# A change to a kernel

A Trainium2 kernel in Tile for eight cores. Each change is traced through the code before it is run; then its result is given, and at the end why.

## The inputs

From the reference program:

~~~python
kernel_name = 'mk_sandwich_d1_jaxref_r4_050e3d'
_drawn_inputs = setup_float32
def setup_float32(seed: int=0):
    np.random.seed(seed)
    _w = jnp.asarray
    def _L0_attn_setup():
        import jax, jax.numpy as jnp
        import numpy as np
        H = 1024
        D = H // 4
        key = jax.random.key(0)
        k1, k2, k3, k4, k5 = jax.random.split(key, 5)
        x = jax.random.normal(k1, (4, 1024, H), dtype=jnp.float32)
        s_in = 1.0 / np.sqrt(H)
        Wqkv = jax.random.normal(k2, (H, 3 * D), dtype=jnp.float32) * s_in
        bqkv = jax.random.normal(k3, (3 * D,), dtype=jnp.float32) * 0.01
        Wo = jax.random.normal(k4, (D, H), dtype=jnp.float32) * (1.0 / np.sqrt(D))
        bo = jax.random.normal(k5, (H,), dtype=jnp.float32) * 0.01
        return {'x': x, 'Wqkv': Wqkv, 'bqkv': bqkv, 'Wo': Wo, 'bo': bo}
    _L0_attn_in = _L0_attn_setup()
    def _L0_ffn_setup():
        import jax, jax.numpy as jnp
        import numpy as np
        D = 1024
        F = 2752
        B, S = (4, 512)
        key = jax.random.key(0)
        k_x, k_g, k_u, k_d = jax.random.split(key, 4)
        scale = 0.02
        return {'x': jax.random.normal(k_x, (B, S, D), dtype=jnp.float32), 'W_gate': jax.random.normal(k_g, (F, D), dtype=jnp.float32) * scale, 'W_up': jax.random.normal(k_u, (F, D), dtype=jnp.float32) * scale, 'W_down': jax.random.normal(k_d, (D, F), dtype=jnp.float32) * scale}
    _L0_ffn_in = _L0_ffn_setup()
    _d = {'L0_attn_x': _L0_attn_in['x'], 'L0_attn_Wqkv': _L0_attn_in['Wqkv'], 'L0_attn_bqkv': _L0_attn_in['bqkv'], 'L0_attn_Wo': _L0_attn_in['Wo'], 'L0_attn_bo': _L0_attn_in['bo'], 'L0_ffn_W_gate': _L0_ffn_in['W_gate'], 'L0_ffn_W_up': _L0_ffn_in['W_up'], 'L0_ffn_W_down': _L0_ffn_in['W_down']}
    _x0 = _d['L0_attn_x']
    _d['L0_attn_x'] = jax.random.normal(jax.random.fold_in(jax.random.key(0), 1), (1, 2048, 1024), dtype=_x0.dtype)
    del _x0
    return _d
def setup_float32(seed=0):
    import zlib
    import numpy as np
    out = dict(_drawn_inputs(seed))
    spreads = {}
    factors = {}
    for name, (base, spread) in spreads.items():
        noise = np.random.default_rng([zlib.crc32(name.encode()), seed]).standard_normal(out[name].shape)
        drawn = base * np.exp(spread * noise) if base else spread * noise
        out[name] = jnp.asarray(drawn.astype(out[name].dtype))
    for name, factor in factors.items():
        out[name] = (out[name] * factor).astype(out[name].dtype)
    return out
def setup_inputs():
    return {k: jnp.asarray(v).astype(jnp.bfloat16) for k, v in setup_float32(0).items()}
~~~

## The kernel

This version passes the check below.

~~~python
import contextlib
from concourse import mybir
from concourse.libnrt import get_dma_mask_from_physical, logical_to_physical_core_id
from concourse.libnrt import PhysicalAddress
from concourse.masks import make_identity
BF = mybir.dt.bfloat16
F32 = mybir.dt.float32
ACT = mybir.ActivationFunctionType
ALU = mybir.AluOpType
AX = mybir.AxisListType
CORES = ("core_a", "core_b", "hbm")
GROUP = [list(range(8))]
P = 128
NT = 22
C1 = 10
D1 = 11
EPS = 1e-5
OUT_ENGINES = 8
def input_shard_spec():
    return {
        "L0_attn_x": (None, CORES, None),
        "L0_ffn_W_gate": (None, CORES),
        "L0_ffn_W_up": (None, CORES),
        "L0_ffn_W_down": (CORES, None),
    }
def route_to_first(arm):
    first = arm.logical - arm.logical % 8
    dst = logical_to_physical_core_id(first, arm.node_id_4 & 1, trn_type="TRN2")
    mask = get_dma_mask_from_physical(arm.pa.phys, dst)
    taken = [e for e in range(16) if mask >> e & 1][-OUT_ENGINES:]
    assert len(taken) == OUT_ENGINES
    pa = PhysicalAddress.from_phys(dst, node_id=arm.node_id_4)
    return pa, sum(1 << e for e in taken)
def kernel(tc, ins, outs):
    nc = tc.nc
    out = outs[0]
    x_in = ins["L0_attn_x"]
    wqkv_in, bqkv_in = ins["L0_attn_Wqkv"], ins["L0_attn_bqkv"]
    wo_in, bo_in = ins["L0_attn_Wo"], ins["L0_attn_bo"]
    wg_in, wu_in, wd_in = ins["L0_ffn_W_gate"], ins["L0_ffn_W_up"], ins["L0_ffn_W_down"]
    ET = mybir.EngineType
    def after(inst, earlier, why):
        tc.add_manual_dep(inst.ins, earlier.ins.name,
                          mybir.DependencyInfo(mybir.DependencyClass.Sync, mybir.DependencyReason.DATA), reason=why)
    es = contextlib.ExitStack()
    with es:
        keep = es.enter_context(tc.sbuf_pool(name="keep", bufs=1))
        natp = es.enter_context(tc.sbuf_pool(name="natp", bufs=1))
        ps_s = es.enter_context(tc.psum_pool(name="ps_s", bufs=4))
        ps_t = es.enter_context(tc.psum_pool(name="ps_t", bufs=2))
        ps_a = es.enter_context(tc.psum_pool(name="ps_a", bufs=2))
        ev_g = keep.tile([P, 8, 2752], BF, name="ev_g")
        ev_u = keep.tile([P, 8, 2752], BF, name="ev_u")
        ev_d = keep.tile([P, 8, NT, P], BF, name="ev_d")
        ev_k = keep.tile([P, 8, 2, 256], BF, name="ev_k")
        ev_v = keep.tile([P, 8, 2, 256], BF, name="ev_v")
        wt1 = keep.tile([P, 2, D1 * P], BF, name="wt1")
        wt2 = keep.tile([P, 2, 1472], BF, name="wt2")
        nat2 = keep.tile([P, NT * P], BF, name="nat2")
        wo = keep.tile([P, 2, 1024], BF, name="wo")
        xb = keep.tile([P, 2, 1024], BF, name="xb")
        qt = keep.tile([P, 2, 256], BF, name="qt")
        vst = keep.tile([P, 2, 256], BF, name="vst")
        bo2 = keep.tile([2, 1024], BF, name="bo2")
        bv = keep.tile([P, 256], BF, name="bv")
        bqk_b = keep.tile([P, 4], BF, name="bqk_b")
        bqk = keep.tile([P, 4], F32, name="bqk")
        ident = keep.tile([P, P], BF, name="ident")
        mhalf = keep.tile([P, 1], F32, name="mhalf")
        stats = keep.tile([P, 2, 12], F32, name="stats")
        mv = keep.tile([P, 2, 3, 2], F32, name="mv")
        rs = keep.tile([P, 2, 3, 1], F32, name="rs")
        mx = keep.tile([P, 2, 7], F32, name="mx")
        sm = keep.tile([P, 2, 8], F32, name="sm")
        hl = keep.tile([P, 2, 2], BF, name="hl")
        nat0 = natp.tile([P, NT * P], BF, tag="n0", name="nat0")
        nat1 = natp.tile([P, NT * P], BF, tag="n1", name="nat1")
        xn = wt2[:, :, 0:1024]
        es.enter_context(tc.manual_schedule(engines={ET.PE, ET.Activation, ET.DVE, ET.Pool, ET.SP}))
        def flat(ap):
            return ap.rearrange("p a b -> p (a b)")
        def load_nat(dst, src, c):
            j0, j1 = (0, C1) if c == 0 else (C1, 21)
            done = nc.sync.dma_start(out=dst[:, j0 * P:j1 * P].rearrange("p (j d) -> p j d", j=j1 - j0),
                                     in_=src[0:2688, :].rearrange("(p j) d -> p j d", j=21)[:, j0:j1, :])
            if c == 1:
                nc.sync.dma_start(out=dst[0:64, 2688:2816], in_=src[2688:2752, :])
            return done
        def ln_finish(t, i, extra=None):
            if extra is None:
                nc.vector.tensor_scalar_add(stats[:, t, 2:3], stats[:, t, 2:3], 1024.0 * EPS)
            else:
                nc.vector.tensor_tensor(out=stats[:, t, 2:3], in0=stats[:, t, 2:3], in1=extra, op=ALU.add)
            nc.vector.bn_aggr(mv[:, t, i, :], stats[:, t, :])
            nc.gpsimd.tensor_tensor(out=rs[:, t, i, :], in0=mv[:, t, i, 1:2], in1=mhalf[:], op=ALU.pow)
        def ln_half(t, h, src):
            nc.vector.bn_stats(stats[:, t, 6 * h:6 * h + 6], src)
        def transpose8(dst, src_blocks, copies, pool=ps_t, tag="pt"):
            n = len(src_blocks) // len(copies)
            pt = pool.tile([P, 8, P], BF, tag=tag, name="pt")
            for j, s in enumerate(src_blocks):
                nc.tensor.transpose(pt[:, j, :], s, ident[:])
            for i, copy in enumerate(copies):
                copy(dst[:, i * n:(i + 1) * n, :], pt[:, i * n:(i + 1) * n, :])
        coll = tc.collective(
            replica_groups=GROUP, shared_outs=[ev_k[:], ev_v[:], ev_g[:], ev_u[:], ev_d[:]], sems=8)
        def bcast(i, dst, src):
            inc = cc.remote_dma_broadcast_einops(dst, src, remote_sem=cc.sems[i], repeat="R p f -> S p R f")
            cc.wait_inc(cc.sems[i], inc, acquire=[dst])
        with tc.sbuf_pool(name="early", bufs=1) as ep:
            wqkv = ep.tile([P, 8, 768], BF, name="wqkv")
            xnT = ep.tile([P, 8, 256], BF, name="xnT")
            kst = ep.tile([P, 2, 256], BF, name="kst")
            wq_src = wqkv_in.rearrange("(k p) f -> p k f", p=P)
            def load_w(c):
                nc.sync.dma_start(out=wqkv[:, :, c * 256:(c + 1) * 256], in_=wq_src[:, :, c * 256:(c + 1) * 256])
            for t in range(2):
                for eng, hs in ((nc.sync, slice(0, 512)), (nc.scalar, slice(512, 1024))):
                    eng.dma_start(out=xb[:, t, hs], in_=x_in[0, t * P:(t + 1) * P, hs])
            load_w(1)
            load_nat(nat0, wg_in, 0)
            load_w(0)
            load_w(2)
            load_nat(nat1, wu_in, 0)
            load_nat(nat0, wg_in, 1)
            wo_load = nc.sync.dma_start(out=wo[:], in_=wo_in.rearrange("(k p) c -> p k c", p=P))
            u2_load = load_nat(nat1, wu_in, 1)
            d_load = nc.sync.dma_start(out=nat2[:, 0:2752], in_=wd_in[:, :])
            nc.scalar.dma_start(out=bqk_b[:], in_=bqkv_in[0:512].rearrange("(k p) -> p k", p=P))
            nc.scalar.dma_start(out=bv[:], in_=bqkv_in[512:768].unsqueeze(0).broadcast_to([P, 256]))
            nc.scalar.dma_start(out=bo2[:], in_=bo_in[:].unsqueeze(0).broadcast_to([2, 1024]))
            nc.vector.memset(kst[:], 0.0)
            warm = ps_s.tile([P, 512], F32, tag="s", name="warm")
            def warm_up(n):
                for i in range(n):
                    nc.tensor.matmul(warm[:], lhsT=kst[:, 0, 0:P], rhs=flat(kst[:]), start=True, stop=True)
            warm_up(15)
            make_identity(nc, ident[:])
            nc.gpsimd.memset(mhalf[:], -0.5)
            cc = coll.__enter__()
            ln_half(0, 0, xb[:, 0, 0:512])
            ln_half(0, 1, xb[:, 0, 512:1024])
            ln_half(1, 0, xb[:, 1, 0:512])
            ln_finish(0, 0)
            ln_half(1, 1, xb[:, 1, 512:1024])
            ln_finish(1, 0)
            nc.gpsimd.tensor_copy(bqk[:], bqk_b[:])
            for t in range(2):
                nc.vector.tensor_scalar(out=xn[:, t, :], in0=xb[:, t, :], scalar1=mv[:, t, 0, 0:1],
                                        scalar2=rs[:, t, 0, :], op0=ALU.subtract, op1=ALU.mult)
            for t in range(2):
                transpose8(xnT[:, :, t * P:(t + 1) * P], [xn[:, t, k * P:(k + 1) * P] for k in range(8)],
                           [nc.vector.tensor_copy])
            def gu_part(slot, natt, c, copy, pool=ps_t, tag="pt"):
                lo, hi = (0, C1) if c == 0 else (C1, NT)
                for j0 in range(lo, hi, 8):
                    j1 = min(j0 + 8, hi)
                    pt = pool.tile([P, 8, P], BF, tag=tag, name="pt")
                    for j in range(j0, j1):
                        if j < 21:
                            nc.tensor.transpose(pt[:, j - j0, :], natt[:, j * P:(j + 1) * P], ident[:])
                        else:
                            nc.tensor.transpose(pt[:, j - j0, 0:64], natt[0:64, j * P:(j + 1) * P], ident[0:64, 0:64])
                    n = min(j1 * P, 2752) - j0 * P
                    done = copy(slot[:, (j0 - lo) * P:(j0 - lo) * P + n], flat(pt[:])[:, 0:n])
                return done
            def gu_send(slot, sem, ev, c):
                lo, hi = (0, C1) if c == 0 else (C1, NT)
                w = min(hi * P, 2752) - lo * P
                bcast(sem, ev[:, :, lo * P:lo * P + w], slot[:, 0:w])
            gu_part(wt1[:, 0, :], nat0, 0, nc.scalar.copy, ps_a, "acc")
            def proj_T(dst, col0, bias0, pool, tag):
                for dh in range(2):
                    ps = pool.tile([P, 256], F32, tag=tag, name="ps")
                    for k in range(8):
                        nc.tensor.matmul(ps[:], lhsT=wqkv[:, k, col0 + dh * P:col0 + (dh + 1) * P],
                                         rhs=xnT[:, k, :], start=(k == 0), stop=(k == 7))
                    last = nc.scalar.activation(dst[:, dh, :], ps[:], ACT.Identity,
                                                bias=bqk[:, bias0 + dh:bias0 + dh + 1])
                return last
            kdone = proj_T(kst, 256, 2, ps_s, "s")
            after(wo_load, kdone, "K first")
            bcast(0, ev_k[:].rearrange("p r a b -> p r (a b)"), flat(kst[:]))
            proj_T(qt, 0, 0, ps_s, "s")
            for t in range(2):
                vps = ps_a.tile([P, 256], F32, tag="acc", name="vps")
                for k in range(8):
                    nc.tensor.matmul(vps[:], lhsT=xnT[:, k, t * P:(t + 1) * P],
                                     rhs=wqkv[:, k, 512:768], start=(k == 0), stop=(k == 7))
                nc.vector.tensor_tensor(out=vst[:, t, :], in0=vps[:], in1=bv[:], op=ALU.add)
            bcast(1, ev_v[:].rearrange("p r a b -> p r (a b)"), flat(vst[:]))
            gu_send(wt1[:, 0, :], 2, ev_g, 0)
        lp = es.enter_context(tc.sbuf_pool(name="late", bufs=1, reuse_waits="tile"))
        prT = lp.tile([P, 16, P], BF, tag="prT", name="prT")
        oT = lp.tile([P, 2, P], BF, name="oT")
        denT = lp.tile([2, P], BF, name="denT")
        att = [None, None]
        x2 = [None, None]
        def one_bank():
            return ps_s.tile([P, 512], F32, tag="s", name="s")
        def scores(t, i):
            s = one_bank()
            for dh in range(2):
                nc.tensor.matmul(s[:], lhsT=qt[:, dh, t * P:(t + 1) * P], rhs=ev_k[:, 2 * i:2 * i + 2, dh, :],
                                 start=(dh == 0), stop=(dh == 1))
            return s
        def row_max(t, i, s):
            nc.vector.reduce_max(mx[:, t, i:i + 1], s[:], axis=AX.X)
            if i == 1:
                nc.vector.tensor_scalar(out=mx[:, t, 4:5], in0=mx[:, t, 0:1], scalar1=mx[:, t, 1:2],
                                        scalar2=-1.0 / 16.0, op0=ALU.max, op1=ALU.mult)
            elif i > 1:
                nc.vector.scalar_tensor_tensor(out=mx[:, t, 8 - i:9 - i], in0=mx[:, t, i:i + 1], scalar=-1.0 / 16.0,
                                               in1=mx[:, t, 4:5] if i == 2 else mx[:, t, 6:7],
                                               op0=ALU.mult, op1=ALU.min)
        def exps(t, c, s):
            pr = lp.tile([P, 1024], BF, tag="pr", bufs=2, name="pr")
            for b in range(2):
                i = 2 * c + b
                nc.scalar.activation(pr[:, b * 512:(b + 1) * 512], s[i][:], ACT.Exp, bias=mx[:, t, 4 + c:5 + c],
                                     scale=1.0 / 16.0, accum_out=sm[:, t, i:i + 1])
            return pr
        def rescale(t, pr):
            nc.vector.tensor_scalar_mul(pr[:], pr[:], sm[:, t, 4:5])
        def factor(t):
            nc.scalar.activation(sm[:, t, 4:5], mx[:, t, 4:5], ACT.Exp, bias=mx[:, t, 5:6], scale=-1.0)
        def filler(n, pool=ps_t, tag="pt"):
            pt = pool.tile([P, 512], F32, tag=tag, name="filler")
            for i in range(n):
                nc.tensor.matmul(pt[:], lhsT=qt[:, 0, 0:P], rhs=flat(qt[:]), start=True, stop=True)
        def prob_T(g, pr, copies, pool=ps_t, tag="pt"):
            transpose8(prT[:, 8 * g:8 * g + 8, :], [pr[:, j * P:(j + 1) * P] for j in range(8)], copies, pool, tag)
        def denominators(t):
            den, part = sm[:, t, 5:6], sm[:, t, 7:8]
            nc.vector.tensor_tensor(out=part, in0=sm[:, t, 2:3], in1=sm[:, t, 3:4], op=ALU.add)
            nc.vector.tensor_tensor(out=den, in0=sm[:, t, 0:1], in1=sm[:, t, 1:2], op=ALU.add)
            yield
            nc.vector.scalar_tensor_tensor(out=den, in0=den, scalar=sm[:, t, 4:5], in1=part,
                                           op0=ALU.mult, op1=ALU.add)
            yield
            nc.vector.tensor_copy(hl[:, t, 0:1], den)
            nc.vector.scalar_tensor_tensor(out=sm[:, t, 6:7], in0=den, scalar=1024.0 * EPS, in1=den,
                                           op0=ALU.mult, op1=ALU.mult)
            yield
            nc.vector.tensor_tensor(out=hl[:, t, 1:2], in0=den, in1=hl[:, t, 0:1], op=ALU.subtract)
            yield
        def den_row(t, copy, pool=ps_t, tag="pt"):
            dps = pool.tile([P, P], F32, tag=tag, name="dps")
            nc.tensor.matmul(dps[0:2, :], lhsT=hl[:, t, :], rhs=ident[:], start=True, stop=True)
            copy(denT[:], dps[0:2, :])
        def values(ops, copies):
            for dh in range(2):
                for kb in range(16):
                    nc.tensor.matmul(ops[dh], lhsT=ev_v[:, kb // 2, kb % 2, dh * P:(dh + 1) * P],
                                     rhs=prT[:, kb, :], start=(kb == 0), stop=(kb == 15))
            for dh in range(2):
                copies[dh](oT[:, dh, :], ops[dh])
        def project(z):
            for h in range(2):
                nc.tensor.matmul(z[h], lhsT=denT[:], rhs=bo2[:, h * 512:(h + 1) * 512], start=True, stop=False)
            for h in range(2):
                hs = slice(h * 512, (h + 1) * 512)
                for dh in range(2):
                    nc.tensor.matmul(z[h], lhsT=oT[:, dh, :], rhs=wo[:, dh, hs], start=False, stop=(dh == 1))
            return z
        def norm_steps(t, z):
            for h in range(2):
                ln_half(t, h, z[h])
            ln_finish(t, 1, extra=sm[:, t, 6:7])
            yield "normed"
            x2[t] = lp.tile([P, 1024], F32, name=f"x2_{t}")
            for h in range(2):
                hs = slice(h * 512, (h + 1) * 512)
                nc.vector.scalar_tensor_tensor(out=x2[t][:, hs], in0=z[h], scalar=rs[:, t, 1, :],
                                               in1=xb[:, t, hs], op0=ALU.mult, op1=ALU.add)
                yield "residual"
                ln_half(t, h, x2[t][:, hs])
                yield "moments"
            ln_finish(t, 2)
            yield "scaled"
            xn2 = lp.tile([P, 1024], BF, tag="pr", bufs=2, name="xn2")
            nc.vector.tensor_scalar(out=xn2[:], in0=x2[t][:], scalar1=mv[:, t, 2, 0:1],
                                    scalar2=rs[:, t, 2, :], op0=ALU.subtract, op1=ALU.mult)
            yield "applied"
            if t == 0:
                att[0] = lp.tile([P, 8, P], BF, name="xn2T0")
            else:
                att[1] = n1b[:, D1 * P:D1 * P + 1024].rearrange("p (k r) -> p k r", k=8)
            transpose8(att[t][:, :, :], [xn2[:, k * P:(k + 1) * P] for k in range(8)],
                       [nc.vector.tensor_copy, nc.scalar.copy])
            nc.vector.tensor_scalar(out=mx[:, t, 0:1], in0=mv[:, t, 1, 0:1], scalar1=rs[:, t, 1, :],
                                    scalar2=-1.0, op0=ALU.mult, op1=ALU.mult)
            nc.scalar.activation(x2[t][:], x2[t][:], ACT.Identity, bias=mx[:, t, 0:1])
            yield
        sA, prA, sB, prB = [], [], [], []
        for i in range(4):
            sA.append(scores(0, i))
            row_max(0, i, sA[i])
            if i == 3:
                factor(0)
            if i % 2:
                prA.append(exps(0, i // 2, sA))
        u1 = gu_part(wt1[:, 1, :], nat1, 0, nc.scalar.copy, ps_a, "acc")
        gu_send(wt1[:, 1, :], 3, ev_u, 0)
        after(u2_load, u1, "K, V first")
        filler(3)
        for i in range(2):
            sB.append(scores(1, i))
        rescale(0, prA[0])
        for g in range(2):
            prob_T(g, prA[g], [nc.vector.tensor_copy])
        for i in range(2, 4):
            sB.append(scores(1, i))
        den0, den1 = denominators(0), denominators(1)
        next(den0)
        row_max(1, 0, sB[0])
        next(den0)
        row_max(1, 1, sB[1])
        next(den0)
        next(den0)
        row_max(1, 2, sB[2])
        values([ps_a.tile([P, P], F32, tag="acc", name="ops")[:] for _ in range(2)],
               [nc.scalar.copy, nc.vector.tensor_copy])
        den_row(0, nc.vector.tensor_copy)
        prB.append(exps(1, 0, sB))
        row_max(1, 3, sB[3])
        factor(1)
        prB.append(exps(1, 1, sB))
        zA = project([ps_t.tile([P, 512], F32, tag="pt", name="z")[:] for _ in range(2)])
        chain0 = norm_steps(0, zA)
        next(chain0)
        rescale(1, prB[0])
        for g in range(2):
            prob_T(g, prB[g], [nc.scalar.copy], ps_a, "acc")
        for _ in den1:
            next(chain0)
        filler(2, ps_a, "acc")
        opsB = [one_bank()[:, 0:P] for _ in range(2)]
        values(opsB, [nc.scalar.copy, nc.scalar.copy])
        den_row(1, nc.scalar.copy, ps_a, "acc")
        zB = project([one_bank()[:] for _ in range(2)])
        chain1 = norm_steps(1, zB)
        for _ in chain0:
            pass
        gu_part(wt2[:, 0, :], nat0, 1, nc.scalar.copy)
        gu_send(wt2[:, 0, :], 4, ev_g, 1)
        ht = natp.tile([P, NT * P], BF, tag="n0", name="ht")
        n1b = natp.tile([P, NT * P], BF, tag="n1", name="n1b")
        def hid(t, j):
            return n1b[:, j * P:(j + 1) * P] if t == 1 and j < C1 else ht[:, j * P:(j + 1) * P]
        def gate_up(t, jp):
            gu = ps_a.tile([P, 4, P], F32, tag="acc", name="gu")
            for q, ev in ((0, ev_g), (2, ev_u)):
                for jj in range(2):
                    j = jp + jj
                    f0 = min(j * P, 2752 - P)
                    for k in range(8):
                        nc.tensor.matmul(gu[:, q + jj, :], lhsT=ev[:, k, f0:f0 + P],
                                         rhs=att[t][:, k, :], start=(k == 0), stop=(k == 7))
            th = lp.tile([P, 2, P], F32, tag="th", bufs=2, name="th")
            src = n1b if t == 1 and jp < C1 else ht
            dst = src[:, jp * P:(jp + 2) * P].rearrange("p (a b) -> p a b", b=P)
            nc.scalar.activation(th[:], gu[:, 0:2, :], ACT.Tanh, scale=0.5)
            nc.vector.scalar_tensor_tensor(out=th[:], in0=th[:], scalar=1.0, in1=gu[:, 0:2, :],
                                           op0=ALU.add, op1=ALU.mult)
            nc.vector.tensor_tensor(out=dst, in0=th[:], in1=gu[:, 2:4, :], op=ALU.mult)
        def d_part(c):
            lo, hi = (0, D1) if c == 0 else (D1, NT)
            if c == 1:
                nc.vector.memset(wt1[0:64, c, 10 * P:11 * P], 0.0)
            for j0 in range(lo, hi, 8):
                j1 = min(j0 + 8, hi)
                pt = ps_t.tile([P, 8, P], BF, tag="pt", name="pt")
                for j in range(j0, j1):
                    if j < 21:
                        src = nat2[:, 0:2688].rearrange("d (p j) -> d j p", j=21)[:, j, :]
                        nc.tensor.transpose(pt[:, j - j0, :], src, ident[:])
                    else:
                        nc.tensor.transpose(pt[:, j - j0, :], nat2[:, 2624:2752], ident[:])
                full = min(j1, 21) - j0
                nc.scalar.mul(wt1[:, c, (j0 - lo) * P:(j0 - lo + full) * P], flat(pt[:, 0:full, :]), 0.5)
                if j1 == NT:
                    nc.scalar.mul(wt1[64:P, c, 10 * P:11 * P], pt[64:P, full, :], 0.5)
            bcast(6 + c, ev_d[:, :, lo:hi, :].rearrange("p r t d -> p r (t d)"), wt1[:, c, :])
        def down(t):
            y = []
            for h in range(2):
                y.append(ps_s.tile([P, 512], F32, tag="s", name="y"))
                for j in range(NT):
                    nc.tensor.matmul(y[h][:], lhsT=hid(t, j),
                                     rhs=ev_d[:, 4 * h:4 * h + 4, j, :], start=(j == 0), stop=(j == NT - 1))
                ln_half(t, h, y[h][:])
            return y
        def finish_steps(t, y):
            ln_finish(t, 0)
            zy = lp.tile([P, 1024], F32, tag="prT", name="zy")
            nc.vector.tensor_scalar_mul(mx[:, t, 1:2], mv[:, t, 0, 0:1], -1.0)
            nc.vector.tensor_scalar(out=zy[:, 0:512], in0=y[0][:], scalar1=mv[:, t, 0, 0:1], scalar2=None,
                                    op0=ALU.subtract)
            nc.scalar.activation(zy[:, 512:1024], y[1][:], ACT.Identity, bias=mx[:, t, 1:2])
            yield
            yo = lp.tile([P, 1024], BF, tag="pr", bufs=2, name="yo")
            orow = out[0].rearrange("(r t p) d -> t p r d", r=8, t=2)[t]
            quarters = [slice(q * 256, (q + 1) * 256) for q in range(4)]
            for qs in quarters:
                nc.vector.scalar_tensor_tensor(out=yo[:, qs], in0=zy[:, qs], scalar=rs[:, t, 0, :],
                                               in1=x2[t][:, qs], op0=ALU.mult, op1=ALU.add)
            lands = [ev_k[:, :, 0, :], ev_k[:, :, 1, :], ev_v[:, :, 0, :], ev_v[:, :, 1, :]]
            with tc.collective(replica_groups=GROUP, shared_outs=[ev_k[:], ev_v[:]], sems=4,
                               alternate_barrier_sems=True) as co:
                for arm in tc.SwitchCoreId([ET.Pool], n=256):
                    pa, mask = route_to_first(arm)
                    rank = arm.logical % 8
                    for q, qs in enumerate(quarters):
                        co.remote_dma(lands[q][:, rank], yo[:, qs], remote_sem=co.sems[q],
                                      pid=pa.pnc, routing_id=pa.rid, dma_engine_mask=mask)
                    if rank == 0:
                        for q in range(4):
                            co.wait_inc(co.sems[q], 8 * OUT_ENGINES, acquire=[lands[q]])
            for q, qs in enumerate(quarters):
                nc.sync.dma_start(out=orow[:, :, qs], in_=lands[q])
            yield
        for jp in range(0, C1, 2):
            next(chain1, None)
            gate_up(0, jp)
            if jp == 6:
                gu_part(wt2[:, 1, :], nat1, 1, nc.scalar.copy)
                gu_send(wt2[:, 1, :], 5, ev_u, 1)
        for _ in chain1:
            pass
        for jp in range(0, C1, 2):
            gate_up(1, jp)
            if jp == 2:
                d_part(0)
            if jp == 6:
                d_part(1)
                coll.__exit__(None, None, None)
        for jp in range(C1, NT, 2):
            gate_up(0, jp)
        fin0 = finish_steps(0, down(0))
        for jp in range(C1, NT, 2):
            next(fin0, None)
            gate_up(1, jp)
        for _ in finish_steps(1, down(1)):
            pass
~~~

## The check

Each version is built for the chip and then run in the instruction-level simulator with its race detector on. The run must end, and the outputs must be finite and agree with the reference within bounds. A version can fail by a data race, a semaphore race, a deadlock, NaN or inf, wrong values, a read of memory that it has not written, or a refusal by the build. The simulator fills memory that was never written with NaN and refuses most reads of bytes that still belong to an earlier tile. Tile gives a tile its slot at its first write; tiles of one tag take their slots in the order in which the code first writes them, while other ready work may be reordered; a deadlock over slots is found when the kernel is built. The race detector takes semaphore waits and drains, with what follows from them, as order. Queue order serves between TensorE's matmuls and transposes, except in the row-tile case below; on another engine it does not order a compute instruction's write after an earlier compute instruction's read, whatever the distance. It also counts as data races, when nothing orders them, two engines on one PSUM bank and 32-partition quadrant, reads included; two matmuls from different row tiles of one tiling mode into one bank and quadrant; and two Pool instructions in which different Q7 cores both read or both write the same 16 partitions, the cores being counted from each operand's start partition. A wait on an engine's compute instruction covers its earlier compute instructions. Most reads of SBUF or PSUM bytes last written under another tensor's name are refused, padding included.

## Change 1, to the kernel above

~~~diff
--- before.py
+++ after.py
@@ -12,7 +12,7 @@
 GROUP = [list(range(8))]
 P = 128
 NT = 22
-C1 = 10
+CH = [0, 8, 14, 22]
 D1 = 11
 EPS = 1e-5
 OUT_ENGINES = 8
@@ -55,9 +55,8 @@
         ev_k = keep.tile([P, 8, 2, 256], BF, name="ev_k")
         ev_v = keep.tile([P, 8, 2, 256], BF, name="ev_v")
         wt1 = keep.tile([P, 2, D1 * P], BF, name="wt1")
-        wt2 = keep.tile([P, 2, 1472], BF, name="wt2")
+        wt2 = keep.tile([P, 2, D1 * P], BF, name="wt2")
         nat2 = keep.tile([P, NT * P], BF, name="nat2")
-        wo = keep.tile([P, 2, 1024], BF, name="wo")
         xb = keep.tile([P, 2, 1024], BF, name="xb")
         qt = keep.tile([P, 2, 256], BF, name="qt")
         vst = keep.tile([P, 2, 256], BF, name="vst")
@@ -73,28 +72,32 @@
         mx = keep.tile([P, 2, 7], F32, name="mx")
         sm = keep.tile([P, 2, 8], F32, name="sm")
         hl = keep.tile([P, 2, 2], BF, name="hl")
+        cv = keep.tile([P, 2, 4], F32, name="cv")
+        wo = natp.tile([P, 2, 1024], BF, tag="wo", name="wo")
         nat0 = natp.tile([P, NT * P], BF, tag="n0", name="nat0")
         nat1 = natp.tile([P, NT * P], BF, tag="n1", name="nat1")
         xn = wt2[:, :, 0:1024]
         es.enter_context(tc.manual_schedule(engines={ET.PE, ET.Activation, ET.DVE, ET.Pool, ET.SP}))
         def flat(ap):
             return ap.rearrange("p a b -> p (a b)")
-        def load_nat(dst, src, c):
-            j0, j1 = (0, C1) if c == 0 else (C1, 21)
-            done = nc.sync.dma_start(out=dst[:, j0 * P:j1 * P].rearrange("p (j d) -> p j d", j=j1 - j0),
+        def load_nat(dst, src, c, at=0):
+            j0, j1 = CH[c], min(CH[c + 1], 21)
+            done = nc.sync.dma_start(out=dst[:, (j0 - at) * P:(j1 - at) * P].rearrange("p (j d) -> p j d", j=j1 - j0),
                                      in_=src[0:2688, :].rearrange("(p j) d -> p j d", j=21)[:, j0:j1, :])
-            if c == 1:
-                nc.sync.dma_start(out=dst[0:64, 2688:2816], in_=src[2688:2752, :])
+            if c == 2:
+                nc.sync.dma_start(out=dst[0:64, (21 - at) * P:(22 - at) * P], in_=src[2688:2752, :])
             return done
-        def ln_finish(t, i, extra=None):
-            if extra is None:
+        def ln_half(t, h, src, eps=None):
+            nc.vector.bn_stats(stats[:, t, 6 * h:6 * h + 6], src)
+            if h == 0 and eps is None:
                 nc.vector.tensor_scalar_add(stats[:, t, 2:3], stats[:, t, 2:3], 1024.0 * EPS)
-            else:
-                nc.vector.tensor_tensor(out=stats[:, t, 2:3], in0=stats[:, t, 2:3], in1=extra, op=ALU.add)
+            elif h == 0:
+                nc.vector.tensor_tensor(out=stats[:, t, 2:3], in0=stats[:, t, 2:3], in1=eps, op=ALU.add)
+        def inv_sqrt(dst, src):
+            nc.gpsimd.tensor_tensor(out=dst, in0=src, in1=mhalf[:], op=ALU.pow)
+        def ln_finish(t, i):
             nc.vector.bn_aggr(mv[:, t, i, :], stats[:, t, :])
-            nc.gpsimd.tensor_tensor(out=rs[:, t, i, :], in0=mv[:, t, i, 1:2], in1=mhalf[:], op=ALU.pow)
-        def ln_half(t, h, src):
-            nc.vector.bn_stats(stats[:, t, 6 * h:6 * h + 6], src)
+            inv_sqrt(rs[:, t, i, :], mv[:, t, i, 1:2])
         def transpose8(dst, src_blocks, copies, pool=ps_t, tag="pt"):
             n = len(src_blocks) // len(copies)
             pt = pool.tile([P, 8, P], BF, tag=tag, name="pt")
@@ -103,7 +106,7 @@
             for i, copy in enumerate(copies):
                 copy(dst[:, i * n:(i + 1) * n, :], pt[:, i * n:(i + 1) * n, :])
         coll = tc.collective(
-            replica_groups=GROUP, shared_outs=[ev_k[:], ev_v[:], ev_g[:], ev_u[:], ev_d[:]], sems=8)
+            replica_groups=GROUP, shared_outs=[ev_k[:], ev_v[:], ev_g[:], ev_u[:], ev_d[:]], sems=10)
         def bcast(i, dst, src):
             inc = cc.remote_dma_broadcast_einops(dst, src, remote_sem=cc.sems[i], repeat="R p f -> S p R f")
             cc.wait_inc(cc.sems[i], inc, acquire=[dst])
@@ -123,9 +126,8 @@
             load_w(2)
             load_nat(nat1, wu_in, 0)
             load_nat(nat0, wg_in, 1)
+            load_nat(nat1, wu_in, 1)
             wo_load = nc.sync.dma_start(out=wo[:], in_=wo_in.rearrange("(k p) c -> p k c", p=P))
-            u2_load = load_nat(nat1, wu_in, 1)
-            d_load = nc.sync.dma_start(out=nat2[:, 0:2752], in_=wd_in[:, :])
             nc.scalar.dma_start(out=bqk_b[:], in_=bqkv_in[0:512].rearrange("(k p) -> p k", p=P))
             nc.scalar.dma_start(out=bv[:], in_=bqkv_in[512:768].unsqueeze(0).broadcast_to([P, 256]))
             nc.scalar.dma_start(out=bo2[:], in_=bo_in[:].unsqueeze(0).broadcast_to([2, 1024]))
@@ -151,21 +153,22 @@
             for t in range(2):
                 transpose8(xnT[:, :, t * P:(t + 1) * P], [xn[:, t, k * P:(k + 1) * P] for k in range(8)],
                            [nc.vector.tensor_copy])
-            def gu_part(slot, natt, c, copy, pool=ps_t, tag="pt"):
-                lo, hi = (0, C1) if c == 0 else (C1, NT)
+            def gu_part(slot, natt, c, copy, pool=ps_t, tag="pt", at=0):
+                lo, hi = CH[c], CH[c + 1]
                 for j0 in range(lo, hi, 8):
                     j1 = min(j0 + 8, hi)
                     pt = pool.tile([P, 8, P], BF, tag=tag, name="pt")
                     for j in range(j0, j1):
                         if j < 21:
-                            nc.tensor.transpose(pt[:, j - j0, :], natt[:, j * P:(j + 1) * P], ident[:])
+                            nc.tensor.transpose(pt[:, j - j0, :], natt[:, (j - at) * P:(j - at + 1) * P], ident[:])
                         else:
-                            nc.tensor.transpose(pt[:, j - j0, 0:64], natt[0:64, j * P:(j + 1) * P], ident[0:64, 0:64])
+                            nc.tensor.transpose(pt[:, j - j0, 0:64], natt[0:64, (j - at) * P:(j - at + 1) * P],
+                                                ident[0:64, 0:64])
                     n = min(j1 * P, 2752) - j0 * P
                     done = copy(slot[:, (j0 - lo) * P:(j0 - lo) * P + n], flat(pt[:])[:, 0:n])
                 return done
             def gu_send(slot, sem, ev, c):
-                lo, hi = (0, C1) if c == 0 else (C1, NT)
+                lo, hi = CH[c], CH[c + 1]
                 w = min(hi * P, 2752) - lo * P
                 bcast(sem, ev[:, :, lo * P:lo * P + w], slot[:, 0:w])
             gu_part(wt1[:, 0, :], nat0, 0, nc.scalar.copy, ps_a, "acc")
@@ -243,41 +246,59 @@
                                            op0=ALU.mult, op1=ALU.mult)
             yield
             nc.vector.tensor_tensor(out=hl[:, t, 1:2], in0=den, in1=hl[:, t, 0:1], op=ALU.subtract)
+            nc.vector.tensor_scalar_mul(part, sm[:, t, 6:7], -1.0 / 1024.0)
             yield
         def den_row(t, copy, pool=ps_t, tag="pt"):
             dps = pool.tile([P, P], F32, tag=tag, name="dps")
             nc.tensor.matmul(dps[0:2, :], lhsT=hl[:, t, :], rhs=ident[:], start=True, stop=True)
             copy(denT[:], dps[0:2, :])
-        def values(ops, copies):
+        def values(ops, copies, first=0, between=None):
             for dh in range(2):
-                for kb in range(16):
+                for i in range(16):
+                    kb = (first + i) % 16
+                    if between is not None and dh == 1 and i == 12:
+                        between()
                     nc.tensor.matmul(ops[dh], lhsT=ev_v[:, kb // 2, kb % 2, dh * P:(dh + 1) * P],
-                                     rhs=prT[:, kb, :], start=(kb == 0), stop=(kb == 15))
+                                     rhs=prT[:, kb, :], start=(i == 0), stop=(i == 15))
             for dh in range(2):
                 copies[dh](oT[:, dh, :], ops[dh])
         def project(z):
             for h in range(2):
-                nc.tensor.matmul(z[h], lhsT=denT[:], rhs=bo2[:, h * 512:(h + 1) * 512], start=True, stop=False)
-            for h in range(2):
                 hs = slice(h * 512, (h + 1) * 512)
+                nc.tensor.matmul(z[h], lhsT=denT[:], rhs=bo2[:, hs], start=True, stop=False)
                 for dh in range(2):
                     nc.tensor.matmul(z[h], lhsT=oT[:, dh, :], rhs=wo[:, dh, hs], start=False, stop=(dh == 1))
             return z
         def norm_steps(t, z):
+            x2[t] = lp.tile([P, 1024], F32, name=f"x2_{t}")
+            r1, mean1 = rs[:, t, 1, :], mv[:, t, 1, 0:1]
             for h in range(2):
-                ln_half(t, h, z[h])
-            ln_finish(t, 1, extra=sm[:, t, 6:7])
+                ln_half(t, h, z[h], eps=sm[:, t, 6:7])
+                yield "moments"
+            ln_finish(t, 1)
             yield "normed"
-            x2[t] = lp.tile([P, 1024], F32, name=f"x2_{t}")
             for h in range(2):
                 hs = slice(h * 512, (h + 1) * 512)
-                nc.vector.scalar_tensor_tensor(out=x2[t][:, hs], in0=z[h], scalar=rs[:, t, 1, :],
+                nc.vector.scalar_tensor_tensor(out=x2[t][:, hs], in0=z[h], scalar=mean1, in1=xb[:, t, hs],
+                                               op0=ALU.subtract, op1=ALU.mult, accum_out=cv[:, t, h:h + 1])
+                yield "products"
+            nc.vector.tensor_scalar(out=cv[:, t, 2:3], in0=cv[:, t, 0:1], scalar1=cv[:, t, 1:2],
+                                    scalar2=2.0 / 1024.0, op0=ALU.add, op1=ALU.mult)
+            nc.vector.tensor_scalar_add(cv[:, t, 3:4], mv[:, t, 0, 1:2], 1.0)
+            yield "cov"
+            nc.vector.scalar_tensor_tensor(out=cv[:, t, 2:3], in0=r1, scalar=sm[:, t, 7:8], in1=cv[:, t, 2:3],
+                                           op0=ALU.mult, op1=ALU.add)
+            nc.vector.scalar_tensor_tensor(out=mv[:, t, 2, 0:1], in0=mean1, scalar=r1, in1=mv[:, t, 0, 0:1],
+                                           op0=ALU.mult, op1=ALU.add)
+            yield "small"
+            nc.vector.scalar_tensor_tensor(out=mv[:, t, 2, 1:2], in0=cv[:, t, 2:3], scalar=r1, in1=cv[:, t, 3:4],
+                                           op0=ALU.mult, op1=ALU.add)
+            inv_sqrt(rs[:, t, 2, :], mv[:, t, 2, 1:2])
+            for h in range(2):
+                hs = slice(h * 512, (h + 1) * 512)
+                nc.vector.scalar_tensor_tensor(out=x2[t][:, hs], in0=z[h], scalar=r1,
                                                in1=xb[:, t, hs], op0=ALU.mult, op1=ALU.add)
                 yield "residual"
-                ln_half(t, h, x2[t][:, hs])
-                yield "moments"
-            ln_finish(t, 2)
-            yield "scaled"
             xn2 = lp.tile([P, 1024], BF, tag="pr", bufs=2, name="xn2")
             nc.vector.tensor_scalar(out=xn2[:], in0=x2[t][:], scalar1=mv[:, t, 2, 0:1],
                                     scalar2=rs[:, t, 2, :], op0=ALU.subtract, op1=ALU.mult)
@@ -285,13 +306,14 @@
             if t == 0:
                 att[0] = lp.tile([P, 8, P], BF, name="xn2T0")
             else:
-                att[1] = n1b[:, D1 * P:D1 * P + 1024].rearrange("p (k r) -> p k r", k=8)
+                att[1] = n1b[:, CH[2] * P:CH[2] * P + 1024].rearrange("p (k r) -> p k r", k=8)
             transpose8(att[t][:, :, :], [xn2[:, k * P:(k + 1) * P] for k in range(8)],
                        [nc.vector.tensor_copy, nc.scalar.copy])
             nc.vector.tensor_scalar(out=mx[:, t, 0:1], in0=mv[:, t, 1, 0:1], scalar1=rs[:, t, 1, :],
                                     scalar2=-1.0, op0=ALU.mult, op1=ALU.mult)
+            yield "transposed"
             nc.scalar.activation(x2[t][:], x2[t][:], ACT.Identity, bias=mx[:, t, 0:1])
-            yield
+            yield "shifted"
         sA, prA, sB, prB = [], [], [], []
         for i in range(4):
             sA.append(scores(0, i))
@@ -300,9 +322,8 @@
                 factor(0)
             if i % 2:
                 prA.append(exps(0, i // 2, sA))
-        u1 = gu_part(wt1[:, 1, :], nat1, 0, nc.scalar.copy, ps_a, "acc")
+        gu_part(wt1[:, 1, :], nat1, 0, nc.scalar.copy, ps_a, "acc")
         gu_send(wt1[:, 1, :], 3, ev_u, 0)
-        after(u2_load, u1, "K, V first")
         filler(3)
         for i in range(2):
             sB.append(scores(1, i))
@@ -318,36 +339,49 @@
         row_max(1, 1, sB[1])
         next(den0)
         next(den0)
+        values([ps_a.tile([P, P], F32, tag="acc", name="ops")[:] for _ in range(2)],
+               [nc.scalar.copy, nc.vector.tensor_copy], between=lambda: den_row(0, nc.vector.tensor_copy))
+        prB.append(exps(1, 0, sB))
         row_max(1, 2, sB[2])
-        values([ps_a.tile([P, P], F32, tag="acc", name="ops")[:] for _ in range(2)],
-               [nc.scalar.copy, nc.vector.tensor_copy])
-        den_row(0, nc.vector.tensor_copy)
-        prB.append(exps(1, 0, sB))
+        zA = project([ps_t.tile([P, 512], F32, tag="pt", name="z")[:] for _ in range(2)])
+        chain0, chain1 = norm_steps(0, zA), None
         row_max(1, 3, sB[3])
         factor(1)
         prB.append(exps(1, 1, sB))
-        zA = project([ps_t.tile([P, 512], F32, tag="pt", name="z")[:] for _ in range(2)])
-        chain0 = norm_steps(0, zA)
-        next(chain0)
+        def run(chain, to):
+            while next(chain, to) != to:
+                pass
+        run(chain0, "normed")
+        gu_part(wt2[:, 0, :], nat0, 1, nc.scalar.copy, ps_a, "acc")
+        prob_T(1, prB[1], [nc.scalar.copy], ps_a, "acc")
         rescale(1, prB[0])
-        for g in range(2):
-            prob_T(g, prB[g], [nc.scalar.copy], ps_a, "acc")
-        for _ in den1:
-            next(chain0)
-        filler(2, ps_a, "acc")
+        prob_T(0, prB[0], [nc.scalar.copy], ps_a, "acc")
+        gu_send(wt2[:, 0, :], 5 - 1, ev_g, 1)
+        next(den1)
+        run(chain0, "products")
+        next(den1)
+        run(chain0, "products")
+        next(den1)
+        run(chain0, "cov")
+        next(den1)
+        run(chain0, "residual")
+        gu_part(wt2[:, 1, :], nat1, 1, nc.scalar.copy, ps_a, "acc")
         opsB = [one_bank()[:, 0:P] for _ in range(2)]
-        values(opsB, [nc.scalar.copy, nc.scalar.copy])
+        values(opsB, [nc.scalar.copy, nc.scalar.copy], first=8)
         den_row(1, nc.scalar.copy, ps_a, "acc")
         zB = project([one_bank()[:] for _ in range(2)])
         chain1 = norm_steps(1, zB)
-        for _ in chain0:
-            pass
-        gu_part(wt2[:, 0, :], nat0, 1, nc.scalar.copy)
-        gu_send(wt2[:, 0, :], 4, ev_g, 1)
+        last = natp.tile([P, 2, 1024], BF, tag="wo", name="last")
+        natc = [last[:, i, :] for i in range(2)]
+        load_nat(natc[0], wg_in, 2, at=CH[2])
+        load_nat(natc[1], wu_in, 2, at=CH[2])
+        nc.sync.dma_start(out=nat2[:, 0:2752], in_=wd_in[:, :])
+        run(chain0, "transposed")
+        gu_send(wt2[:, 1, :], 5, ev_u, 1)
         ht = natp.tile([P, NT * P], BF, tag="n0", name="ht")
         n1b = natp.tile([P, NT * P], BF, tag="n1", name="n1b")
         def hid(t, j):
-            return n1b[:, j * P:(j + 1) * P] if t == 1 and j < C1 else ht[:, j * P:(j + 1) * P]
+            return n1b[:, j * P:(j + 1) * P] if t == 1 and j < CH[2] else ht[:, j * P:(j + 1) * P]
         def gate_up(t, jp):
             gu = ps_a.tile([P, 4, P], F32, tag="acc", name="gu")
             for q, ev in ((0, ev_g), (2, ev_u)):
@@ -358,7 +392,7 @@
                         nc.tensor.matmul(gu[:, q + jj, :], lhsT=ev[:, k, f0:f0 + P],
                                          rhs=att[t][:, k, :], start=(k == 0), stop=(k == 7))
             th = lp.tile([P, 2, P], F32, tag="th", bufs=2, name="th")
-            src = n1b if t == 1 and jp < C1 else ht
+            src = n1b if t == 1 and jp < CH[2] else ht
             dst = src[:, jp * P:(jp + 2) * P].rearrange("p (a b) -> p a b", b=P)
             nc.scalar.activation(th[:], gu[:, 0:2, :], ACT.Tanh, scale=0.5)
             nc.vector.scalar_tensor_tensor(out=th[:], in0=th[:], scalar=1.0, in1=gu[:, 0:2, :],
@@ -367,7 +401,7 @@
         def d_part(c):
             lo, hi = (0, D1) if c == 0 else (D1, NT)
             if c == 1:
-                nc.vector.memset(wt1[0:64, c, 10 * P:11 * P], 0.0)
+                nc.vector.memset(wt2[0:64, c, 10 * P:11 * P], 0.0)
             for j0 in range(lo, hi, 8):
                 j1 = min(j0 + 8, hi)
                 pt = ps_t.tile([P, 8, P], BF, tag="pt", name="pt")
@@ -378,10 +412,10 @@
                     else:
                         nc.tensor.transpose(pt[:, j - j0, :], nat2[:, 2624:2752], ident[:])
                 full = min(j1, 21) - j0
-                nc.scalar.mul(wt1[:, c, (j0 - lo) * P:(j0 - lo + full) * P], flat(pt[:, 0:full, :]), 0.5)
+                nc.scalar.mul(wt2[:, c, (j0 - lo) * P:(j0 - lo + full) * P], flat(pt[:, 0:full, :]), 0.5)
                 if j1 == NT:
-                    nc.scalar.mul(wt1[64:P, c, 10 * P:11 * P], pt[64:P, full, :], 0.5)
-            bcast(6 + c, ev_d[:, :, lo:hi, :].rearrange("p r t d -> p r (t d)"), wt1[:, c, :])
+                    nc.scalar.mul(wt2[64:P, c, 10 * P:11 * P], pt[64:P, full, :], 0.5)
+            bcast(8 + c, ev_d[:, :, lo:hi, :].rearrange("p r t d -> p r (t d)"), wt2[:, c, :])
         def down(t):
             y = []
             for h in range(2):
@@ -395,51 +429,62 @@
             ln_finish(t, 0)
             zy = lp.tile([P, 1024], F32, tag="prT", name="zy")
             nc.vector.tensor_scalar_mul(mx[:, t, 1:2], mv[:, t, 0, 0:1], -1.0)
-            nc.vector.tensor_scalar(out=zy[:, 0:512], in0=y[0][:], scalar1=mv[:, t, 0, 0:1], scalar2=None,
-                                    op0=ALU.subtract)
+            quarters = [slice(q * 256, (q + 1) * 256) for q in range(4)]
+            for qs in quarters[:2]:
+                nc.vector.tensor_scalar(out=zy[:, qs], in0=y[0][:, qs], scalar1=mv[:, t, 0, 0:1], scalar2=None,
+                                        op0=ALU.subtract)
             nc.scalar.activation(zy[:, 512:1024], y[1][:], ACT.Identity, bias=mx[:, t, 1:2])
             yield
             yo = lp.tile([P, 1024], BF, tag="pr", bufs=2, name="yo")
             orow = out[0].rearrange("(r t p) d -> t p r d", r=8, t=2)[t]
-            quarters = [slice(q * 256, (q + 1) * 256) for q in range(4)]
             for qs in quarters:
                 nc.vector.scalar_tensor_tensor(out=yo[:, qs], in0=zy[:, qs], scalar=rs[:, t, 0, :],
                                                in1=x2[t][:, qs], op0=ALU.mult, op1=ALU.add)
             lands = [ev_k[:, :, 0, :], ev_k[:, :, 1, :], ev_v[:, :, 0, :], ev_v[:, :, 1, :]]
-            with tc.collective(replica_groups=GROUP, shared_outs=[ev_k[:], ev_v[:]], sems=4,
+            parts = [(0, 0, 64), (0, 64, P), (1, 0, P), (2, 0, P), (3, 0, P)]
+            with tc.collective(replica_groups=GROUP, shared_outs=[ev_k[:], ev_v[:]], sems=len(parts),
                                alternate_barrier_sems=True) as co:
                 for arm in tc.SwitchCoreId([ET.Pool], n=256):
                     pa, mask = route_to_first(arm)
                     rank = arm.logical % 8
-                    for q, qs in enumerate(quarters):
-                        co.remote_dma(lands[q][:, rank], yo[:, qs], remote_sem=co.sems[q],
+                    for i, (q, p0, p1) in enumerate(parts):
+                        co.remote_dma(lands[q][p0:p1, rank], yo[p0:p1, quarters[q]], remote_sem=co.sems[i],
                                       pid=pa.pnc, routing_id=pa.rid, dma_engine_mask=mask)
                     if rank == 0:
-                        for q in range(4):
-                            co.wait_inc(co.sems[q], 8 * OUT_ENGINES, acquire=[lands[q]])
-            for q, qs in enumerate(quarters):
-                nc.sync.dma_start(out=orow[:, :, qs], in_=lands[q])
-            yield
-        for jp in range(0, C1, 2):
-            next(chain1, None)
-            gate_up(0, jp)
-            if jp == 6:
-                gu_part(wt2[:, 1, :], nat1, 1, nc.scalar.copy)
-                gu_send(wt2[:, 1, :], 5, ev_u, 1)
-        for _ in chain1:
-            pass
-        for jp in range(0, C1, 2):
-            gate_up(1, jp)
-            if jp == 2:
-                d_part(0)
-            if jp == 6:
-                d_part(1)
-                coll.__exit__(None, None, None)
-        for jp in range(C1, NT, 2):
-            gate_up(0, jp)
+                        for i, (q, p0, p1) in enumerate(parts):
+                            co.wait_inc(co.sems[i], 8 * OUT_ENGINES, acquire=[lands[q][p0:p1]])
+            for q, p0, p1 in parts:
+                nc.sync.dma_start(out=orow[p0:p1, :, quarters[q]], in_=lands[q][p0:p1])
+            yield
+        def gate_up_chunk(t, c, between=()):
+            between = list(between)
+            for jp in range(CH[c], CH[c + 1], 2):
+                gate_up(t, jp)
+                if between:
+                    between.pop(0)()
+            for rest in between:
+                rest()
+        def steps(chain, n):
+            def go():
+                for _ in range(n):
+                    next(chain, None)
+            return go
+        def third_g():
+            gu_part(wt1[:, 0, :], natc[0], 2, nc.scalar.copy, at=CH[2])
+            gu_send(wt1[:, 0, :], 6, ev_g, 2)
+        def third_u():
+            gu_part(wt1[:, 1, :], natc[1], 2, nc.scalar.copy, at=CH[2])
+            gu_send(wt1[:, 1, :], 7, ev_u, 2)
+        steps(chain1, 3)()
+        gate_up_chunk(0, 0, [steps(chain1, 4), steps(chain1, 3), steps(chain1, 1), steps(chain1, 1)])
+        steps(chain0, 9)()
+        gate_up_chunk(1, 0, [third_g, third_u, steps(chain1, 9)])
+        gate_up_chunk(0, 1, [lambda: d_part(0)])
+        gate_up_chunk(1, 1, [lambda: d_part(1)])
+        coll.__exit__(None, None, None)
+        gate_up_chunk(0, 2)
         fin0 = finish_steps(0, down(0))
-        for jp in range(C1, NT, 2):
-            next(fin0, None)
-            gate_up(1, jp)
+        next(fin0)
+        gate_up_chunk(1, 2, [steps(fin0, 1), steps(fin0, 9)])
         for _ in finish_steps(1, down(1)):
             pass
~~~

### Trace

1. Hunks in order.
 - `C1` becomes `CH = [0, 8, 14, 22]`, three chunks.
 - `wt2` shrinks from 1472 to `D1 * P` = 1408 columns.
 - `wo` moves from `keep` to `natp` tag "wo". `cv` [P,2,4] F32 is new.
 - `load_nat` and `gu_part` gain `at`. `ln_half` takes `eps`. `ln_finish` loses `extra`. `inv_sqrt` is new.
 - `sems=10`. The early u load moves before `wo`; `d_load` leaves; `after(u2_load, ...)` is dropped.
 - `denominators` writes `part`. `values` gains `first` and `between`. `project` is reordered.
 - `norm_steps` computes the third statistics from a covariance.
 - The main sequence is reordered; `last` takes tag "wo"; `nat2` is loaded late.
 - `d_part` stages in `wt2`, semaphores 8 and 9. `finish_steps` sends five parts.
 - The tail loops are rewritten.

2. Chunk geometry. Chunk 0 is j 0..7, 1024 columns; chunk 1 is 8..13, 768; chunk 2 is 14..21, width 2752-1792 = 960. Sends cover 0:1024, 1024:1792, 1792:2752, which tile `ev_g` exactly. In `load_nat` c=2, j0=14, j1=21, destination (0..7)*128 = 0:896, and the remainder goes to rows 0:64, columns 896:1024. `natc[i]` has 1024 columns, so it fits. `gu_part` c=2 reads (j-14)*128 for j=14..20 and `natt[0:64, 896:1024]` for 21. The rows read are the rows written. n = 2752-1792 = 960, within 8*128.
 In `gate_up`, j=21 gives f0 = 2624, the overlapping window, unchanged. Hidden index pairs with `nat2[:, 2624:2752]`, with the lower 64 rows zeroed in `wt2[0:64, c, 1280:1408]`. That matches.

3. Space. `wt2` loses 2*64*2 = 256 bytes; `cv` adds 32. `wo` and `last` are both [P,2,1024] BF in one slot of 4096 bytes. The total is smaller or equal. The `late` pool tile list is the same.

4. Can `last` be first written while `wo` is still read? The readers of `wo` are `project(zA)` and `project(zB)`. `last` is created after `zB = project(...)`, and its first write is the load on SP. The release of `wo` depends on all its accessors, which precede on PE; the SP queue waits. Later SP instructions are the two loads, `nat2`, then output stores. PE does not need SP before zB: the wo load came early. No cycle here. `wo_load` follows `kdone` through `after`; SP ahead of it has the u part 1 load, which depends on nothing. Then SP waits for `kdone`, on PE and ACT, needing wqkv loaded earlier. Closed.

5. Tag n0/n1: `ht` takes `nat0`'s slot, whose last reader is `gu_part(wt2[:, 0, :], nat0, 1...)`, and `n1b` takes `nat1`'s, last read by `gu_part(wt2[:, 1, :], nat1, 1...)`. Both come before `ht` is traced. `att[1]` uses `n1b` columns 14*128 = 1792 to 2816, exactly NT*P. `hid(1, j)` for j<14 uses n1b 0:1792; j≥14 uses `ht`. No overlap. For t=1, j≥14 `ht` columns 14..21 must follow `down(0)`, which reads ht 14..21: `fin0 = finish_steps(0, down(0))` precedes `gate_up_chunk(1, 2)`. Columns 0..13 of ht hold t=0. Good. `att[1]` is read until `gate_up_chunk(1,2)`; nothing overwrites it.
 The closure `norm_steps` refers to `n1b`, assigned before chain1 reaches that line. chain1 starts being advanced at `steps(chain1, 3)()`. Closed.

6. `xn = wt2[:, :, 0:1024]` is read by xnT transposes, later overwritten by `gu_part(wt2[:,0,:], nat0, 1)`. Tracked. xn index [t, k*P] is within 1408.

7. PSUM slots. ps_t (2), ps_a (2), ps_s (4), each one bank. ps_s: warm, then proj ps (4), then sA 4, sB 4, opsB 2, zB 2, y. At sB[2], slots released by exps of sA. At `opsB`, the prior sB[0..1] were read by exps(1,0). zB needs sB[2], sB[3], read by exps(1,1), traced earlier. opsB 0 and 1 take the older slots. Closed.
 ps_t: prA's transposes used pt; zA takes both ps_t slots via `project` before chain0. z is read by chain0 to "residual" twice. Any ps_t request between zA and the final zA read? `gu_part(wt2[:,0])` uses ps_a; `prob_T` ps_a; `den_row(1, ..., ps_a)`; `gu_part(wt2[:,1])` ps_a; then chain0 runs on to transposed, whose `transpose8` uses ps_t after both residuals. chain0 order: z[0] slot read last by residual 0. Closed.
 `den_row(0, ...)` inside `values` via `between`: pool ps_t. At that time ps_t holds prA's transposes; one slot for dps, then two z. The third in rotation is fine: dps is copied by DVE before z[1] or z[0]. DVE order: after `next(den0)` twice, the copy of dps comes before the copy of ops[1]. ops copies: scalar for dh 0, vector for dh 1. The dps copy waits for the den matmul, which is traced before kb 12 of dh 1. PE proceeds to finish. Closed.

8. Does the interleaved den matmul break the accumulation? dps is its own bank, so its `start=True` clears another bank's bits. ops[1]'s group is in its own slot. PSUM page: the zero region is the one bank. Closed. In `project`, each z[h] is a separate bank. Closed.

9. The `hl` read: den_row(0) needs den0's fourth step. den0 is advanced: next 1 (part, den), 2, 3 (hl 0), 4 (hl 1 and `part`). Four calls appear: two before row_max(1,1), two after. Good. den1 likewise has four `next(den1)`, before `den_row(1)`. den1 step 1 needs sm[1,0..3] from both exps: traced. Step 2 needs sm[1,4] from `factor(1)`: traced.
 `part` is sm 7:8; step 4 sets sm7 = -(1024*EPS*den²)/1024 = -EPS*den². Reads of part in step 2 are earlier. sm6 stays as 1024 EPS den².

10. Rescaling. `rescale(0, prA[0])` and `rescale(1, prB[0])` use sm4. prob_T(1, prB[1]) before prob_T(0): g picks the prT half, and `values(first=8)` starts at kb 8. All 16 kb are covered with start at i=0, stop at i=15. prT WAR against values(0) is tracked.

11. The "pr" tag, bufs 2: order prA0, prA1, prB0, prB1, xn2(0), xn2(1), yo0, yo1. xn2(0)'s first write follows chain0's second residual; prB0's reader, prob_T(0), is traced earlier. prB1's reader, prob_T(1), is traced earlier too. Closed.
 `prT` shared with `zy`: zy's first write follows down(0); prT [16*128*2 = 4096] and zy 4096. prT's readers end at values B. zy(1) waits zy(0) readers, fin0's yo. fin0 must be finished earlier: `steps(fin0,1)` at the first gap emits yo and the collective. `next(fin0)` emits zy. Closed.

12. Do the statistics agree? mean of z is mv[t,1,0]; var1 includes eps·den² (the addition of 1024·EPS·den² to stats slot 2, the count·variance of even elements: bn_aggr divides by 1024). So r1 = 1/sqrt(var+EPS den²). x2 unshifted = z·r1 + x. Shifted x2 = (z-mean)r1 + x. var(x2) = r1²·var(z) + 2 r1 cov + var(x). `mv[t,1,1]` includes eps; r1²·(V) = 1 where V = var+EPS den²; so r1² var = 1 - r1² EPS den². cv3 = mv[t,0,1] + 1, where mv[t,0,1] includes EPS: var(x)+EPS+1. cv2 = r1·(-EPS den²) + 2cov; then mv[2,1] = cv2·r1 + cv3. Correct with EPS. cov = sum((z-mean)·x)/1024: factor 2/1024 present. mv[2,0] = mean1·r1 + mean(x): mean of the unshifted residual. xn2 uses the unshifted x2, since the shift comes after transposition. Correct.
 Is mv[t,0] still the first statistic? `finish_steps`' ln_finish(t,0) comes after down; `ln_finish(0,0)` in fin0. chain0/1 are done by then. Good.
 x2 holds scratch products first, then is overwritten by the residual; same engine DVE WAW, ordered by the traced dependency.

13. `accum_out` on `scalar_tensor_tensor`: op1 is mult. The question is whether accum reduces by add. The SBUF and Vector pages describe an accumulator output; whether the accumulate operation is a sum here is a builder detail the Trainium skill does not say. The formula needs a sum and has no separate reduce operand; a default sum is the natural meaning. One PSUM input, one SBUF: legal. Precision: F32 output.

14. `ln_half` now adds eps after h==0 only. For y in `down`, `ln_half(t, h, y)` adds 1024·EPS, and x likewise. In the early part ln_half(0,0), (0,1), (1,0) then finish. Good. Eps is added to stats[2], then ln_half h=1 writes 6:12. No overlap. For t=0 norm with `eps=sm6`: sm6 written at den0 step 3. For t=1, sm6 at den1 step 3: before chain1.

15. Run the chain0 yields. `run(chain0, "normed")` emits moments, moments, normed. `run "products"` twice, `"cov"`, then `run "residual"`: emits small first (next returns "small", not equal), then residual h=0. sm7 (part) is used in "small": den0 finished. Then `run "transposed"`: residual h=1, applied, transposed. `steps(chain0, 9)` emits the shift. If `next(chain, to)` exhausted it would return `to`; no infinite loop.
 chain1: steps 3 = moments, moments, normed; 4 = products, products, cov, small; 3 = residual, residual, applied; 1 = transposed; 1 = shifted. chunk 0 has jp 0,2,4,6: four slots. Then att[1] is set before `gate_up_chunk(1, 0)`. Good.

16. PSUM during chain1: zB in ps_s, next ps_s use is y. gate_up uses ps_a. transposes use ps_t. Closed.

17. Staging reuse. `third_g` writes wt1[:,0,:] after send sem 2; the send's read is tracked as a DMA read. wt1 part 1: send sem 3. `d_part` writes wt2[:,c], after sends 4 and 5. `gu_send(wt2[:, 1, :], 5, ev_u, 1)` comes well after its fill. Widths: 960 and 1408 fit. Semaphores 0..9 are each used once: 0 K, 1 V, 2 g0, 3 u0, 4 g1, 5 u1, 6 g2, 7 u2, 8 and 9 d. `sems=10` covers them.
 Queue order on Pool: does a send block a `inv_sqrt` needed for it? Send 4 waits for gu_part wt2[0], then its wait_inc sits on Pool or the consumer; the code does not show which. inv_sqrt for chain0's third follows send 4 in trace, and the first `ln_finish(0,1)` pow precedes it. Peers reach send 4 without needing anything after it. No cycle.

18. `d_part(0)` runs in `gate_up_chunk(0, 1)`, reading `nat2` loaded by SP after the `last` loads. SP waits for zB, finished. `coll.__exit__` follows d_part(1) and third_u's send. `gate_up_chunk(0, 2)` reads ev_g/ev_u chunk 2, acquired earlier in `third_g`.

19. The final collective. Five parts; `lands[q][p0:p1, rank]` for p 0:64 and 64:128. Both halves use distinct semaphores, each raised by 8 senders × 8 engines. Is a 64-partition copy on 8 engines still raising 8? The constant `OUT_ENGINES` counts mask engines; 64 divides by 8, as 128 does. The wait covers exact bytes. The stores read `lands[q][p0:p1]` into `orow[p0:p1]`. `sems=len(parts)` is 5. Two collectives with alternating barriers, the second traced after the first. `next(fin0)` then `steps(fin0,1)` emits it once; `steps(fin0, 9)` ends with default None. Reuse of ev_k lands by t=1 is ordered by the SP store at rank 0 and the collective entry, the same shape with more parts. Alternate barrier semaphores number two uses. The total of semaphores is 10 then 5; the printed code does not give the limit.

20. zy quarters: y[0][:, 0:256] and 256:512 on DVE; ACT reads y[1], a different bank. z reads in chain: DVE only. ps `pt` in `transpose8` for xn2: copies by DVE and ACT of halves of one bank; these must be serialised, and the Tile layer tracks same-bank pairs. Unchanged.

21. Weighing. Arithmetic, slots, staging and semaphores all close. The riskiest new access is the load into `last` over `wo`, closed by its place after `zB = project(...)`. Residual doubts are the accumulator's operation in `accum_out=cv[:, t, h:h + 1]` and the five-way final send. The forecast is a pass.

Verdict before the run: it passes the check (chance of passing: 75 in 100).

### Result

The version passed the check.

## Why change 1 passed

A near version deadlocked:

~~~text
concourse.bass_interp.DeadlockException: Deadlock detected!
Tile ht_574 (needed by I-618, InstTensorTensor from kernel.py::398) is waiting for a slot of tag 'n0' of pool 'natp' (bufs=1); all of that tag's slots are held by nat0_134.
Tile gu_668 (needed by I-669, InstMatmult from kernel.py::390) is waiting for a slot of tag 'acc' of pool 'ps_a' (bufs=2); all of that tag's slots are held by gu_582, gu_625.
If the tiles on a line above must be live at the same time, raise bufs= for their tag or give some of them another tag.
Core 0, ins I-619, InstTensorScalarPtr from kernel.py::284 deadlocked waiting for instruction I-618, InstTensorTensor from kernel.py::398 to start in instruction I-619
[cut]
~~~

From that version to this one (the hunks that bear on the fault; 5 others are left out):

~~~diff
--- before.py
+++ after.py
@@ -75,4 +74,5 @@
         hl = keep.tile([P, 2, 2], BF, name="hl")
         cv = keep.tile([P, 2, 4], F32, name="cv")
+        wo = natp.tile([P, 2, 1024], BF, tag="wo", name="wo")
         nat0 = natp.tile([P, NT * P], BF, tag="n0", name="nat0")
         nat1 = natp.tile([P, NT * P], BF, tag="n1", name="nat1")
@@ -129,7 +129,4 @@
             load_nat(nat1, wu_in, 1)
             wo_load = nc.sync.dma_start(out=wo[:], in_=wo_in.rearrange("(k p) c -> p k c", p=P))
-            late_load = load_nat(nat0, wg_in, 2)
-            load_nat(nat1, wu_in, 2)
-            d_load = nc.sync.dma_start(out=nat2[:, 0:2752], in_=wd_in[:, :])
             nc.scalar.dma_start(out=bqk_b[:], in_=bqkv_in[0:512].rearrange("(k p) -> p k", p=P))
             nc.scalar.dma_start(out=bv[:], in_=bqkv_in[512:768].unsqueeze(0).broadcast_to([P, 256]))
@@ -375,4 +372,9 @@
         zB = project([one_bank()[:] for _ in range(2)])
         chain1 = norm_steps(1, zB)
+        last = natp.tile([P, 2, 1024], BF, tag="wo", name="last")
+        natc = [last[:, i, :] for i in range(2)]
+        load_nat(natc[0], wg_in, 2, at=CH[2])
+        load_nat(natc[1], wu_in, 2, at=CH[2])
+        nc.sync.dma_start(out=nat2[:, 0:2752], in_=wd_in[:, :])
         run(chain0, "transposed")
         gu_send(wt2[:, 1, :], 5, ev_u, 1)
@@ -469,8 +471,8 @@
             return go
         def third_g():
-            gu_part(wt1[:, 0, :], nat0, 2, nc.scalar.copy)
+            gu_part(wt1[:, 0, :], natc[0], 2, nc.scalar.copy, at=CH[2])
             gu_send(wt1[:, 0, :], 6, ev_g, 2)
         def third_u():
-            gu_part(wt1[:, 1, :], nat1, 2, nc.scalar.copy)
+            gu_part(wt1[:, 1, :], natc[1], 2, nc.scalar.copy, at=CH[2])
             gu_send(wt1[:, 1, :], 7, ev_u, 2)
         steps(chain1, 3)()
~~~

The place most easily broken is the first write of `ht`. It takes the only "n0" slot, which `nat0` holds until its last reader has run. In this version that reader is `gu_part(wt2[:, 0, :], nat0, 1, ...)`, written well before the first `gate_up`. Chunk 2 is instead read from `last`, by `gu_part(wt1[:, 0, :], natc[0], 2, nc.scalar.copy, at=CH[2])`. `last` reuses the slot of `wo`, whose final reader, `project` for `zB`, stands before the loads into it.

In the near version `third_g` still transposed from `nat0`, and it runs only after `gate_up(1, 0)`, behind all four `gate_up(0, jp)` of chunk 0. The message says I-618 needs `ht_574` while `nat0_134` holds 'n0'. I-618 is the multiply of `gate_up(0, 0)` into `dst`: only that `tensor_tensor` line of `gate_up` writes `ht`, and `gate_up(0, 0)` is the first to run it. While it waits, DVE's later I-619 waits too, `gu_582` and `gu_625` stay held, and `gu_668` gets no 'acc' slot. TensorE therefore never reaches the `nat0` transposes that would free the slot.

The rule, from the message and Tile's slot handling: with `bufs=1`, every reader of the old tile must be reachable before the new tile's first write. `nat1` and `n1b` had the same shape; the printed part of the message does not name them.

On a chip. No chip run of this version is shown, and a pass in the simulator leaves that open.

The trace in hindsight. Step 5 decided it: `nat0`'s and `nat1`'s last readers "come before `ht` is traced", and step 4 covered the replacement slot. Step 21 ranked `last` over `wo` as riskiest, although the near version broke on `nat0` and `ht`.

Step 18 is false in "ev_g/ev_u chunk 2, acquired earlier in `third_g`": that acquires `ev_g` only, and `third_u` acquires `ev_u`. Step 4's "the two loads" are two calls but four DMAs.

Step 13 (sum in `accum_out`) and step 19 (64 partitions still give 64 counts) rested on guesses; the pass agrees with both in the simulator, the first only as far as the check's bounds on the outputs can tell. Step 17 left open where the wait sits: `cc.wait_inc` holds no engine by default.

To carry over. When a change splits a staged load so that part of the old tile is read later, check for a `bufs=1` tag that each last read of the old tile is issued before the first write of the tile that takes its slot, counting the PSUM slots that the blocked engine would release.
